# A change to a kernel

A Trainium2 kernel in raw Bass for eight cores. Each change is traced through the code before it is run; then its result is given, and at the end why.

## The inputs

From the reference program:

~~~python
kernel_name = 'mk_seq_preln_d1_jaxref_1024_e91f5b'
~~~

The reference program's inputs, by name, type and shape, before any split over the cores:

~~~text
L0_attn_x: float32 [8, 2048, 1024]
L0_attn_time_decay: float32 [1024]
L0_attn_time_first: float32 [1024]
L0_attn_time_mix_k: float32 [1, 1, 1024]
L0_attn_time_mix_v: float32 [1, 1, 1024]
L0_attn_time_mix_r: float32 [1, 1, 1024]
L0_attn_W_key: float32 [1024, 1024]
L0_attn_W_value: float32 [1024, 1024]
L0_attn_W_receptance: float32 [1024, 1024]
L0_attn_W_output: float32 [1024, 1024]
L0_ffn_router_w: float32 [1024, 16]
L0_ffn_router_bias: float32 [16]
L0_ffn_expert_gate_w: float32 [15, 1024, 512]
L0_ffn_expert_up_w: float32 [15, 1024, 512]
L0_ffn_expert_down_w: float32 [15, 512, 1024]
L0_ffn_conv_w: float32 [512, 1024, 3]
L0_ffn_shared_up_w: float32 [1024, 512]
L0_ffn_shared_down_w: float32 [512, 1024]
~~~

## The kernel

This version passes the check below. Parts that the changes do not touch are left out, as marked.

~~~python
import numpy as np
import concourse.bass as bass
import concourse.mybir as mybir
from concourse.bass_utils import run_bass_kernel_spmd
from contextlib import ExitStack
F32 = mybir.dt.float32
BF16 = mybir.dt.bfloat16
I32 = mybir.dt.int32
U32 = mybir.dt.uint32
AF = mybir.ActivationFunctionType
OP = mybir.AluOpType
AX = mybir.AxisListType
B, T, C = 8, 2048, 1024
CC = 8
NT = T // 128
NCH = 4
NU = NCH * CC
NE = 15
I = 512
ICC = 4
EPS = 1e-5
CAP = 320
NS = NE * CAP
PASSES = -(-T // CAP)
TOKTILES = [(o, min(128, CAP - o)) for o in range(0, CAP, 128)]
NTT = len(TOKTILES)
NCOL = NE * NTT
NTAB = 128 * NCOL
S_LAST = NCH - 1
NW = 4
CASTED = (2, 3, 5, 6, 8, 9, 11, 12, 14)
CAST_UNITS = range(6, 24)
NY = 6
WO_AT = {1: [(0, 0)], 2: [(0, 1)], 3: [(1, 0)], 4: [(1, 1)], 5: [(2, 0), (2, 1)], 6: [(3, 0)], 7: [(3, 1)]}
class Done:
    def __init__(self, sem, ms, px):
        self.sem, self.ms, self.px, self.v = sem, ms, px, 0
    def __call__(self, inst, key=None):
        inst.then_inc(self.sem, 1)
        self.v += 1
        if key is not None:
            self.ms[self.px + ":" + key] = self.v
def stages():
    s = lambda q, ic: (("S", q), ic)
    out = [("ln2", 11), ("g", s(0, 0)), ("T2", 11), ("u", s(0, 0)), ("lg", 2),
           ("g", s(0, 1)), ("wo", 12), ("u", s(0, 1)), ("rk", 2),
           ("g", s(0, 2)), ("wo", 13), ("ln2", 12), ("u", s(0, 2)),
           ("g", s(0, 3)), ("wo", 14), ("ln2", 13), ("T2", 12), ("u", s(0, 3)),
           ("g", s(1, 0)), ("wo", 15), ("ln2", 14), ("T2", 13), ("u", s(1, 0)),
           ("g", s(1, 1)), ("ln2", 15), ("T2", 14), ("u", s(1, 1)), ("sd", 0),
           ("g", s(1, 2)), ("T2", 15), ("sd", 1), ("u", s(1, 2)), ("lg", 3),
           ("g", s(1, 3)), ("sd", 2), ("rk", 3), ("u", s(1, 3)), ("sd", 3),
           ("g", s(2, 0)), ("sd", 4), ("u", s(2, 0)), ("sd", 5),
           ("g", s(2, 1)), ("sd", 6), ("u", s(2, 1)), ("sd", 7),
           ("g", s(2, 2)), ("u", s(2, 2)), ("g", s(2, 3)), ("u", s(2, 3)),
           ("g", s(3, 0)), ("sd", 8), ("u", s(3, 0)), ("sd", 9),
           ("g", s(3, 1)), ("sd", 10), ("u", s(3, 1)), ("sd", 11),
           ("g", s(3, 2)), ("u", s(3, 2)), ("g", s(3, 3)), ("T", 0), ("u", s(3, 3))]
    for e in range(NE):
        for ic in range(ICC):
            out += [("g", (("E", e), ic)), ("u", (("E", e), ic))]
            if e == 0:
                out.append(("sd", 12 + ic))
        if e + 1 < NE:
            out.append(("T", e + 1))
        out.append(("dn", e))
    return out
def build_one(ms, rec):
    nc = bass.Bass("TRN2", target_bir_lowering=False)
    def MS(key):
        return 1 if rec else ms[key]
    def dram(name, shape, dt=F32, kind="ExternalInput"):
        return nc.dram_tensor(name, shape, dt, kind=kind)
# ... lines 74 to 81 left out
    ew_d = dram("ew", [NE, 128, 3 * 4096])
    cw_d = dram("cw", [ICC, 128, 24 * 128])
    su_d = dram("su", [128, ICC * C])
    sd_d = dram("sd", [128, ICC * C])
    rw_d = dram("rw", [128, CC * 16])
    wb_d = dram("wb_d", [len(CASTED), 128, 3 * 4096], BF16, "Internal")
    ln2_d = dram("ln2_d", [T + CAP, C], BF16, "Internal")
    l2T_d = dram("l2T_d", [NCH, 128, CC * 528], BF16, "Internal")
    tab_d = dram("tab_d", [NTAB + 2 * T, 2], F32, "Internal")
# ... lines 91 to 93 left out
    BASE = 16512
    pos = [BASE]
    def place(name, shape, dt, off=None):
        n = int(np.prod(shape[1:])) * (2 if dt == BF16 else 4)
        if off is None:
            off = pos[0]
            pos[0] += -(-n // 32) * 32
        return nc.alloc_sbuf_tensor_at(name, shape, dt, offset=off), off
    wqkv, o_a = place("wqkv", [128, CC, 3, CC, 128], BF16)
    mix0, o_m0 = place("mix0", [128, 3, CC, 512], BF16)
    mix1, o_m1 = place("mix1", [128, 3, CC, 512], BF16)
    mix = [mix0, mix1]
    wo, o_b = place("wo_sb", [128, CC, C], BF16)
# ... lines 107 to 112 left out
    xr1, _ = place("xr1", [128, C], F32)
    xr = [xr0, xr1]
    ln1tok, _ = place("ln1tok", [128, C], BF16)
    x1r0, o_x1 = place("x1r0", [128, C], F32)
    x1r1, _ = place("x1r1", [128, C], F32)
# ... lines 118 to 120 left out
    PQ1, _ = place("PQ1", [128, 2, 516], F32)
    PQ = [PQ0, PQ1]
    EV = [place(f"EV{i}", [128, 2, 512], F32)[0] for i in range(2)]
    DN, _ = place("DN", [128, 2, 512], F32)
    par, _ = place("par_sb", [128, 40], F32)
    cst, _ = place("cst_sb", [128, 80], F32)
    tri, _ = place("tri_sb", [128, 384], BF16)
    rwS, _ = place("rw_sb", [128, CC, 16], BF16)
    ewt, _ = place("ewt", [128, CC], F32)
    eut, _ = place("eut", [128, CC], F32)
    epst, _ = place("epst", [128, 1], F32)
    car, _ = place("car", [128, CC, 2], F32)
# ... lines 133 to 135 left out
    lg, _ = place("lg", [128, 4, 16], F32)
    m8, _ = place("m8", [128, 4, 8], F32)
    i8, _ = place("i8", [128, 4, 8], U32)
    oh, _ = place("oh", [128, 4, 2, 16], F32)
    ohr, _ = place("ohr", [128, 4, 2, 16], F32)
    ohb, _ = place("ohb", [128, 4, 16], BF16)
    dl, _ = place("dl", [128, 4, 20], F32)
    cnt, _ = place("cnt", [128, 16], F32)
    ssum, _ = place("ssum", [128, 4], F32)
    okt, _ = place("okt", [128, NT, 2], F32)
    kpt, _ = place("kpt", [128, NT, 2], F32)
    slt, _ = place("slt", [128, NT, 2], F32)
    ef, _ = place("ef", [128, NT, 2], F32)
    rk, _ = place("rk", [128, NT, 2], F32)
    tks, _ = place("tks", [128, NT, 2, 2], F32)
    rowi, _ = place("rowi", [128, NT, 2], I32)
    w15, _ = place("w15", [128, NT], F32)
    flg, _ = place("flg", [128, 1], F32)
    flg_i, _ = place("flg_i", [128, 1], I32)
    assert pos[0] <= 212863, pos[0]
    w_off = [o_a + 24576, o_m1, o_m0, o_a]
    wt = [place(f"wt{j}", [128, 3 * 4096], BF16, w_off[j])[0] for j in range(NW)]
    cwS = [place(f"cwS{ic}", [128, 24, 128], BF16, o_m0 + 6144 * ic)[0] for ic in range(ICC)]
    suS, _ = place("suS", [128, ICC, CC, 128], BF16, o_a)
    sdS, _ = place("sdS", [128, ICC, C], BF16, o_a + 8192)
    xg = [place(f"xg{j}", [128, NTT, C], BF16, o_b + 6144 * j)[0] for j in range(2)]
    l2r = [place(f"l2r{j}", [128, C], BF16, o_b + 12288 + 2048 * j)[0] for j in range(2)]
    lnS = [place("lnS0", [128, CC, 528], BF16, o_lt)[0], place("lnS1", [128, CC, 528], BF16, o_x)[0]]
    hS = [place(f"hS{j}", [128, ICC, 512], BF16, o_y0 + 4096 * j)[0] for j in range(2)]
    hE = [place(f"hE{j}", [128, ICC, CAP], BF16, o_y1 + 2560 * j)[0] for j in range(2)]
    tabS, _ = place("tabS", [128, NCOL, 2], F32, o_y1 + 5120)
    idxS, _ = place("idxS", [128, NCOL], I32, o_y1 + 5632)
# ... lines 168 to 171 left out
    fbs, _ = place("fbs", [128, CAP], F32, o_m1)
    fby = [place(f"fby{j}", [128, C], F32, o_m1 + 2048 + 4096 * j)[0] for j in range(3)]
    fbl, _ = place("fbl", [128, C], BF16, o_m1 + 14336)
    fbx = [place(f"fbx{j}", [128, C], F32, o_a + 4096 * j)[0] for j in range(3)]
    fidx, _ = place("fidx", [128, 2, NT], I32, o_a + 12288)
    fidx1, _ = place("fidx1", [128, NT], I32, o_a + 12416)
    fwm, _ = place("fwm", [128, NT, 2], F32, o_a + 12480)
    fz, _ = place("fz", [128, C], F32, o_a + 16384)
    TM = lambda b, cc: par[:, 16 + 8 * b + cc:17 + 8 * b + cc]
    IOTA = cst[:, 0:16]
    RB = cst[:, 16:32]
    TOK = cst[:, 32:48]
    DUMP = cst[:, 48:80].rearrange("p (t k) -> p t k", k=2)
    TRI = tri[:, 0:128]
    ONES = tri[:, 128:256]
    EYE = tri[:, 256:384]
# ... lines 188 to 190 left out
    def lns(q):
        return ln2T if q == S_LAST else lnS[q % 2]
    def xsrc(g):
        return x1r[g - 2] if g in (2, 3) else xr[g % 2]
    def w_gu(e, ic, j):
        return wt[e % NW][:, (2 * ic + j) * C:(2 * ic + j + 1) * C].rearrange("p (k o) -> p k o", k=CC)
    def w_dn(e):
        return wt[e % NW][:, 8192:12288].rearrange("p (k o) -> p k o", k=ICC)
    plan = stages()
    gn = {}
    for what, a in plan:
        if what == "g":
            gn[a] = len(gn)
    with ExitStack() as st:
        sem = lambda n: st.enter_context(nc.semaphore(n))
        ps = st.enter_context(nc.psum_tensor("ps", [128, 8, 512], F32))
        pt = [ps[:, 6 + j, :].bitcast(BF16).rearrange("p (k t) -> p k t", k=CC) for j in range(2)]
        s_pe, s_dv, s_sc, s_pl = sem("s_pe"), sem("s_dv"), sem("s_sc"), sem("s_pl")
# ... lines 209 to 217 left out
        s_cw = [sem(f"s_cw{i}") for i in range(ICC)]
        s_su, s_sd = sem("s_su"), sem("s_sd")
        s_wb = [sem(f"s_wb{i}") for i in range(len(CASTED))]
        s_ew = [[sem(f"s_ew{j}_{p}") for p in range(3)] for j in range(NW)]
        s_eb = [[sem(f"s_eb{j}_{p}") for p in range(3)] for j in range(NW)]
        s_ls = [sem(f"s_ls{i}") for i in range(2)]
        s_l2r = [sem(f"s_l2r{i}") for i in range(2)]
        s_t0, s_tb, s_tab, s_z = sem("s_t0"), sem("s_tb"), sem("s_tab"), sem("s_z")
# ... lines 226 to 228 left out
        PE, DV, SC, PL = Done(s_pe, ms, "t"), Done(s_dv, ms, "v"), Done(s_sc, ms, "s"), Done(s_pl, ms, "p")
        def ytile(e, j):
            return e * NTT + j
        def w_here(eng, e, p):
            nth = len([f for f in range(e % NW, e + 1, NW) if (f in CASTED) == (e in CASTED)])
            eng.wait_ge((s_eb if e in CASTED else s_ew)[e % NW][p], 16 * nth)
        def acc_no(what, a):
            return acc_order.index((what, a))
        acc_order = []
        for what, a in plan:
            if what == "sd":
                acc_order.append(("sd", a))
            if what == "dn":
                acc_order += [("dn", ytile(a, j)) for j in range(NTT)]
        def ring_free(eng, n):
            if n >= NY:
                eng.wait_ge(s_acc[n % NY], 16 * (n // NY))
            elif n >= 4:
                eng.wait_ge(s_pe, MS(f"t:u{gn[(('S', 1), ICC - 1)]}"))
        def acc_all(eng, n):
            for r in range(NY):
                k = (n - r + NY - 1) // NY
                if k > 0:
                    eng.wait_ge(s_acc[r], 16 * k)
        main = ExitStack()
        blk = main.enter_context(nc.Block())
        @blk.tensor
        def _(t):
# ... lines 257 to 274 left out
            def turn1(g):
                t.wait_ge(s_sc, MS(f"s:ln1n{g}"))
                if g >= 1:
                    t.wait_ge(s_dv, MS(f"v:l1t{g - 1}"))
                else:
                    t.wait_ge(s_tri, 16)
                for kc in range(CC):
                    mm = t.transpose(pt[0][:, kc, :], ln1tok[:, 128 * kc:128 * (kc + 1)], EYE)
                PE(mm, f"T1_{g}")
            def turn2(g):
                c, i = g // 4, g % 4
                t.wait_ge(s_sc, MS(f"s:ln2n{g}"))
                if g >= 1:
                    t.wait_ge(s_sc, MS(f"s:l2t{g - 1}"))
                for kc in range(CC):
                    mm = t.transpose(pt[1][:, kc, :], ln2tok[g % 2][:, 128 * kc:128 * (kc + 1)], EYE)
                PE(mm, f"T2_{g}")
            def wo_half(g, h):
                c, i = g // 4, g % 4
                if g == 0 and h == 0:
                    t.wait_ge(s_wo, 16)
                if i == 0 and h == 0:
                    t.wait_ge(s_dv, MS(f"v:y{8 * c + 7}"))
                if g >= 1:
                    t.wait_ge(s_dv, MS(f"v:x1_{g - 1}_{h}"))
                for kc in range(CC):
                    mm = t.matmul(ps[:, 4 + h, :], yT[c % 2][:, kc, 128 * i:128 * (i + 1)],
                                  wo[:, kc, 512 * h:512 * (h + 1)], start=(kc == 0), stop=(kc == CC - 1))
                PE(mm, f"wo{g}_{h}")
            def logits(c):
                if c == 0:
                    t.wait_ge(s_rw, 16)
                t.wait_ge(s_sc, MS(f"s:l2t{4 * c + 3}"))
                t.wait_ge(s_dv, MS(f"v:rkf{c - 1}" if c >= 1 else "v:l1t15"))
                for i in range(4):
                    for kc in range(CC):
                        mm = t.matmul(ps[:, 6, 16 * i:16 * (i + 1)], ln2T[:, kc, 16 + 128 * i:144 + 128 * i],
                                      rwS[:, kc, :], start=(kc == 0), stop=(kc == CC - 1))
                PE(mm, f"lg{c}")
            def ranks(c):
                t.wait_ge(s_dv, MS(f"v:oh{c}"))
                for i in range(4):
                    for j in range(i):
                        t.matmul(ps[:, 6, 16 * i:16 * (i + 1)], ONES, ohb[:, j, :], start=(j == 0), stop=False)
                    t.matmul(ps[:, 6, 16 * i:16 * (i + 1)], TRI, ohb[:, i, :], start=(i == 0), stop=True)
                for j in range(4):
                    mm = t.matmul(ps[:, 6, 64:80], ONES, ohb[:, j, :], start=(j == 0), stop=(j == 3))
                PE(mm, f"rk{c}")
            def gate(a):
# ... lines 324 to 332 left out
                if kind == "S":
                    if q == 0:
                        t.wait_ge(s_cw[ic], 16)
                    if ic == 0 and q < S_LAST:
                        t.wait_ge(s_ls[q % 2], 16 * (q // 2 + 1))
# ... lines 338 to 352 left out
            def up(a):
# ... lines 354 to 363 left out
                for kc in range(CC):
# ... lines 365 to 367 left out
                    else:
                        mm = t.matmul(ps[:, pu, 0:CAP], w_gu(q, ic, 1)[:, kc, :], xgT[q % 2][:, kc, :],
                                      start=(kc == 0), stop=(kc == CC - 1))
                PE(mm, f"u{n}")
            def shared_down(g):
                c, i = g // 4, g % 4
                if g == 0:
                    t.wait_ge(s_sd, 16)
                    t.wait_ge(s_dv, MS("v:x1_15_1"))
                else:
                    t.wait_ge(s_dv, MS(f"v:so{g - 1}"))
                t.wait_ge(s_dv, MS(f"v:h{gn[(('S', c), ICC - 1)]}"))
                for h in range(2):
                    for kc in range(ICC):
                        mm = t.matmul(ps[:, 4 + h, :], hS[c % 2][:, kc, 128 * i:128 * (i + 1)],
                                      sdS[:, kc, 512 * h:512 * (h + 1)], start=(kc == 0), stop=(kc == ICC - 1))
                PE(mm, f"sd{g}")
            def turn_rows(e):
                t.wait_ge(s_xg[e % 2], 16 * NTT * (e // 2 + 1))
                for j, (o, w) in enumerate(TOKTILES):
                    q = ytile(e, j)
                    if q == 0:
                        t.wait_ge(s_dv, MS(f"v:rkf{S_LAST}"))
                    elif q == 1:
                        t.wait_ge(s_sc, MS("s:l2t15"))
# ... lines 393 to 399 left out
            def down(e):
                w_here(t, e, 2)
                t.wait_ge(s_dv, MS(f"v:h{gn[(('E', e), ICC - 1)]}"))
                for j, (o, w) in enumerate(TOKTILES):
                    q = ytile(e, j)
                    for h in range(2):
                        if q == 0:
                            t.wait_ge(s_dv, MS("v:so15"))
                        elif h == 0:
                            t.wait_ge(s_sc, MS(f"s:y{q - 1}"))
                        else:
                            t.wait_ge(s_dv, MS(f"v:yo{q - 1}"))
                        for kc in range(ICC):
                            mm = t.matmul(ps[0:w, 4 + h, :], hE[e % 2][:, kc, o:o + w],
                                          w_dn(e)[:, kc, 512 * h:512 * (h + 1)],
# ... lines 415 to 456 left out
        def _(v):
            def settle():
                v.wait_ge(s_dv, DV.v)
            def stats1(g):
                v.wait_ge((s_x if g < 2 else s_x0)[g % 2], 16)
                for h in range(2):
                    DV(v.bn_stats(bns[g % 2][:, h, :], xsrc(g)[:, 512 * h:512 * (h + 1)]))
                settle()
                if g >= 2:
                    v.wait_ge(s_sc, MS(f"s:ln1n{g - 2}"))
                DV(v.bn_aggr(st1[g % 2][:, 6:8], bns[g % 2][:].rearrange("p a b -> p (a b)")), f"st{g}")
            def land1(g):
                c, i = g // 4, g % 4
                if c >= 1 and i == 0:
                    settle()
                    DV(v.tensor_copy(lnT[:, :, 15:16], lnT[:, :, 527:528]))
                v.wait_ge(s_pe, MS(f"t:T1_{g}"))
                DV(v.tensor_copy(lnT[:, :, 16 + 128 * i:144 + 128 * i], pt[0]), f"l1t{g}")
            def diff(s):
                if s >= 2:
                    v.wait_ge(s_pe, MS(f"t:r{8 * (s - 1) - 1}"))
                v.wait_ge(s_dv, MS(f"v:l1t{4 * s + 3}"))
                DV(v.tensor_tensor(mix[s % 2][:, 2], cur, prev, OP.subtract), f"diff{s}")
            def mixmul(s, b):
                settle()
                for cc in range(CC):
                    DV(v.tensor_scalar(mix[s % 2][:, b, cc, :], mix[s % 2][:, 2, cc, :], TM(b, cc), None, OP.mult))
            def mixadd(s, b):
                settle()
                DV(v.tensor_tensor(mix[s % 2][:, b], mix[s % 2][:, b], prev, OP.add), f"x{'kvr'[b]}{s}")
            def y(n):
                s, d = n // CC, n % CC
                if d == 0 and s >= 2:
                    v.wait_ge(s_pe, MS(f"t:wo{4 * (s - 2) + 3}_1"))
                v.wait_ge(s_sc, MS(f"s:rec{n}"))
                DV(v.tensor_tensor(yT[s % 2][:, d, :], DN[:, 0, :], ps[:, 2 + n % 2, :], OP.mult), f"y{n}")
            def wkv(n):
# ... lines 494 to 515 left out
                v.wait_ge(s_sc, MS(f"s:E{n}"))
                v.wait_ge(s_dv, MS(f"v:dn{n}"))
                DV(v.scalar_tensor_tensor(ps[:, 2 + p, :], ps[:, 2 + p, :], 1.0, DN[:, 1, :], OP.add, OP.mult), f"D{n}")
            def x1add(g, h):
                half = slice(512 * h, 512 * (h + 1))
                v.wait_ge(s_pe, MS(f"t:wo{g}_{h}"))
                v.wait_ge(s_x1l[g % 2], 16 * (g // 2 + 1))
                DV(v.tensor_tensor(x1r[g % 2][:, half], x1r[g % 2][:, half], ps[:, 4 + h, :], OP.add), f"x1_{g}_{h}")
            def top2(c):
                gs = slice(4 * c, 4 * c + 4)
                if c == 0:
                    v.wait_ge(s_cst, 16)
                v.wait_ge(s_pe, MS(f"t:lg{c}"))
                DV(v.tensor_tensor(lg[:], ps[:, 6, 0:64].rearrange("p (a b) -> p a b", a=4),
                                   RB.unsqueeze(1).broadcast_to([128, 4, 16]), OP.add), f"lgev{c}")
# ... lines 531 to 548 left out
            def place_rows(c):
                gs = slice(4 * c, 4 * c + 4)
                v.wait_ge(s_pe, MS(f"t:rk{c}"))
                settle()
                DV(v.tensor_tensor(lg[:], ps[:, 6, 0:64].rearrange("p (a b) -> p a b", a=4),
# ... lines 554 to 588 left out
            def hmul(a):
# ... lines 590 to 594 left out
                if kind == "S":
                    if ic == 0:
                        v.wait_ge(s_pe, MS(f"t:sd{4 * (q - 2) + 3}" if q >= 2 else "t:wo11_1"))
                    DV(v.tensor_tensor(hS[q % 2][:, ic, :], sg[n % 2][:], ps[:, pu, :], OP.mult), f"h{n}")
                else:
                    if ic == 0:
                        v.wait_ge(s_pe, MS(f"t:d{ytile(q - 2, NTT - 1)}_1" if q >= 2 else "t:wo15_1"))
                    DV(v.tensor_tensor(hE[q % 2][:, ic, :], sg[n % 2][:, 0:CAP], ps[:, pu, 0:CAP], OP.mult), f"h{n}")
            def shared_out(g):
                n = acc_no("sd", g)
                v.wait_ge(s_pe, MS(f"t:sd{g}"))
                v.wait_ge(s_l2r[g % 2], 16 * (g // 2 + 1))
                ring_free(v, n)
                DV(v.scalar_tensor_tensor(ysb[n % NY][:], l2r[g % 2][:], w15[:, g:g + 1],
                                          ps[:, 4:6, :].rearrange("p a b -> p (a b)"), OP.mult, OP.add), f"so{g}")
            def land_rows(e):
                for j, (o, w) in enumerate(TOKTILES):
                    q = ytile(e, j)
                    if q % 2 == 1:
                        v.wait_ge(s_pe, MS(f"t:T{q}"))
                        DV(v.tensor_copy(xgT[e % 2][:, :, o:o + w], pt[1][:, :, 0:w]), f"xt{q}")
            def yout(e):
                for j, (o, w) in enumerate(TOKTILES):
                    q = ytile(e, j)
                    n = acc_no("dn", q)
                    v.wait_ge(s_pe, MS(f"t:d{q}_1"))
                    ring_free(v, n)
                    DV(v.tensor_scalar(ysb[n % NY][0:w, 512:1024], ps[0:w, 5, :], tabS[0:w, q, 1:2], None, OP.mult),
                       f"yo{q}")
# ... lines 624 to 665 left out
            for what, a in plan:
# ... lines 667 to 678 left out
                        settle()
                        DV(v.tensor_copy(flg_i[:], flg[:]), "flag")
                elif what == "sd":
                    if a == 4:
                        v.wait_ge(s_tab, 16)
                        DV(v.tensor_copy(idxS[:], tabS[:, :, 0]), "idx")
                    shared_out(a)
                elif what == "T":
                    if a == 0:
                        for i in range(2):
                            v.wait_ge(s_x1s[i], 16 * 8)
# ... lines 690 to 695 left out
        def _(s_):
            def ln_stats(src, scr, junk):
                SC(s_.activation(junk, src, AF.Copy, accum_out=scr[:, 0:1]))
                s_.wait_ge(s_sc, SC.v)
                SC(s_.activation(scr[:, 1:2], scr[:, 0:1], AF.Copy, scale=-1.0 / C))
                s_.wait_ge(s_sc, SC.v)
                SC(s_.activation(junk, src, AF.Square, bias=scr[:, 1:2], accum_out=scr[:, 2:3]))
                s_.wait_ge(s_sc, SC.v)
                SC(s_.activation(scr[:, 3:4], scr[:, 2:3], AF.Ln, scale=1.0 / C, bias=epst[:]))
                s_.wait_ge(s_sc, SC.v)
                SC(s_.activation(scr[:, 4:5], scr[:, 3:4], AF.Exp, scale=-0.5))
                s_.wait_ge(s_sc, SC.v)
                SC(s_.activation(scr[:, 5:6], scr[:, 1:2], AF.Copy, scale=scr[:, 4:5]))
            def first1(g):
                scr = st1[g % 2]
                s_.wait_ge(s_dv, MS(f"v:st{g}"))
                SC(s_.activation(scr[:, 3:4], scr[:, 7:8], AF.Ln, bias=epst[:]))
                SC(s_.activation(scr[:, 1:2], scr[:, 6:7], AF.Copy, scale=-1.0))
                s_.wait_ge(s_sc, SC.v - 1)
                SC(s_.activation(scr[:, 4:5], scr[:, 3:4], AF.Exp, scale=-0.5))
                s_.wait_ge(s_sc, SC.v)
                SC(s_.activation(scr[:, 5:6], scr[:, 1:2], AF.Copy, scale=scr[:, 4:5]))
            def stat1(g):
                s_.wait_ge(s_x[g % 2], 16 * ((g - 4) // 2 + 2))
                s_.wait_ge(s_pe, MS(f"t:T1_{g - 1}"))
                ln_stats(xr[g % 2][:], st1[g % 2], ln1tok[:])
            def norm1(g):
                s_.wait_ge(s_sc, SC.v)
                if g >= 1:
                    s_.wait_ge(s_pe, MS(f"t:T1_{g - 1}"))
                SC(s_.activation(ln1tok[:], xsrc(g)[:], AF.Identity, scale=st1[g % 2][:, 4:5], bias=st1[g % 2][:, 5:6]),
                   f"ln1n{g}")
            def stat2(g):
                s_.wait_ge(s_dv, MS(f"v:x1_{g}_1"))
                if g == 0:
                    s_.wait_ge(s_z, 16 * NTT)
                if g >= 2:
                    s_.wait_ge(s_pe, MS(f"t:T2_{g - 2}"))
                    s_.wait_ge(s_l2s[g % 2], 16 * (g // 2))
                ln_stats(x1r[g % 2][:], st2[g % 2], ln2tok[g % 2][:])
            def norm2(g):
                s_.wait_ge(s_sc, SC.v)
                SC(s_.activation(ln2tok[g % 2][:], x1r[g % 2][:], AF.Identity, scale=st2[g % 2][:, 4:5],
                                 bias=st2[g % 2][:, 5:6]), f"ln2n{g}")
            def land2(g):
                c, i = g // 4, g % 4
                if i == 0 and c >= 1:
                    s_.wait_ge(s_l2T, 16 * c)
                    s_.wait_ge(s_pe, MS(f"t:lg{c - 1}"))
                    s_.wait_ge(s_sc, SC.v)
                    SC(s_.activation(ln2T[:, :, 14:16], ln2T[:, :, 526:528], AF.Copy))
                if g == 0:
                    s_.wait_ge(s_dv, MS("v:halo"))
                s_.wait_ge(s_pe, MS(f"t:T2_{g}"))
                SC(s_.activation(ln2T[:, :, 16 + 128 * i:144 + 128 * i], pt[1], AF.Copy), f"l2t{g}")
            def st_ln2(g):
                s_.wait_ge(s_sc, MS(f"s:ln2n{g}"))
                s_.dma_start(ln2_d[128 * g:128 * (g + 1), :], ln2tok[g % 2][:]).then_inc(s_l2s[g % 2], 16)
            def st_l2T(c):
                s_.wait_ge(s_sc, MS(f"s:l2t{4 * c + 3}"))
                s_.dma_start(l2T_d[c], ln2T[:].rearrange("p k t -> p (k t)")).then_inc(s_l2T, 16)
            def ex_k(n):
                if n >= 2:
                    s_.wait_ge(s_dv, MS(f"v:dn{n - 2}"))
                s_.wait_ge(s_pe, MS(f"t:k{n}"))
                SC(s_.activation(EV[n % 2][:, 1, :], ps[:, 0, :], AF.Exp), f"e{n}")
            def ex_r(n):
                s_.wait_ge(s_pe, MS(f"t:r{n}"))
                SC(s_.activation(ps[:, 2 + n % 2, :], ps[:, 2 + n % 2, :], AF.Exp, scale=-1.0), f"E{n}")
            def rec_(n):
                s_.wait_ge(s_dv, MS(f"v:D{n}"))
                SC(s_.activation(ps[:, 2 + n % 2, :], ps[:, 2 + n % 2, :], AF.Ln))
                s_.wait_ge(s_sc, SC.v)
                SC(s_.activation(ps[:, 2 + n % 2, :], ps[:, 2 + n % 2, :], AF.Exp, scale=-1.0), f"rec{n}")
            def rex(c):
                s_.wait_ge(s_dv, MS(f"v:dl{c}"))
                SC(s_.activation(dl[:, :, 0:17], dl[:, :, 0:17], AF.Exp), f"rex{c}")
            def silu(a):
                n = gn[a]
                if n == 0:
                    s_.wait_ge(s_dv, MS("v:y31"))
                s_.wait_ge(s_pe, MS(f"t:g{n}"))
                if n >= 2:
                    s_.wait_ge(s_dv, MS(f"v:h{n - 2}"))
                w = 512 if a[0][0] == "S" else CAP
                SC(s_.activation(sg[n % 2][:, 0:w], ps[:, 2 * (n % 2), 0:w], AF.Silu), f"si{n}")
            def land_rows(e):
                for j, (o, w) in enumerate(TOKTILES):
                    q = ytile(e, j)
                    if q % 2 == 0:
                        s_.wait_ge(s_pe, MS(f"t:T{q}"))
                        SC(s_.activation(xgT[e % 2][:, :, o:o + w], pt[0][:, :, 0:w], AF.Copy), f"xt{q}")
            def yout(e):
                for j, (o, w) in enumerate(TOKTILES):
                    q = ytile(e, j)
                    n = acc_no("dn", q)
                    s_.wait_ge(s_pe, MS(f"t:d{q}_0"))
                    ring_free(s_, n)
                    SC(s_.activation(ysb[n % NY][0:w, 0:512], ps[0:w, 4, :], AF.Copy, scale=tabS[0:w, q, 1:2]), f"y{q}")
# ... lines 795 to 863 left out
        def _(g_):
            pieces = [(k, p) for k in range(len(CASTED)) for p in range(3)]
            def to_bf16(m):
                k, p = pieces[m]
                g_.dma_start(wb_d[k][:, 4096 * p:4096 * (p + 1)], ew_d[CASTED[k]][:, 4096 * p:4096 * (p + 1)]
                             ).then_inc(s_wb[k], 16)
            def carry(n):
                d, p = n % CC, n % 2
                g_.wait_ge(s_dv, MS(f"v:dn{n}"))
                PL(g_.tensor_copy(car[:, d, :].unsqueeze(2), PQ[p][:, :, 512:513]), f"co{n}")
                if CC <= n + 2 < NU:
                    g_.wait_ge(s_pl, MS(f"p:co{n + 2 - CC}"))
                    PL(g_.tensor_copy(PQ[p][:, :, 0:1], car[:, (n + 2) % CC, :].unsqueeze(2)), f"ci{n + 2}")
            def table(c):
                g_.wait_ge(s_dv, MS(f"v:rows{c}"))
                if c == 0:
                    g_.wait_ge(s_t0, 16)
                for g in range(4 * c, 4 * c + 4):
                    for k in range(2):
                        g_.indirect_dma_start(tab_d[:], bass.IndirectOffsetOnAxis(ap=rowi[:, g, k:k + 1], axis=0),
                                              tks[:, g, k, :], None).then_inc(s_tb, 16)
            def expert_w(e):
                if e in CASTED:
                    return
                for p in range(3):
                    if e <= 1:
                        g_.wait_ge(s_pe, MS("t:r31"))
                    elif p < 2:
                        g_.wait_ge(s_pe, MS(f"t:u{gn[(('E', e - NW), 2 * p + 1)]}"))
                    else:
                        g_.wait_ge(s_pe, MS(f"t:d{ytile(e - NW, NTT - 1)}_1"))
                    g_.dma_start(wt[e % NW][:, 4096 * p:4096 * (p + 1)], ew_d[e][:, 4096 * p:4096 * (p + 1)]
                                 ).then_inc(s_ew[e % NW][p], 16)
            def rows_in(e):
                if e == 0:
                    g_.wait_ge(s_dv, MS("v:idx"))
                    g_.wait_ge(s_pe, MS("t:wo15_1"))
                    for i in range(2):
                        g_.wait_ge(s_l2s[i], 16 * 8)
                if e >= 2:
                    g_.wait_ge(s_pe, MS(f"t:T{ytile(e - 2, NTT - 1)}"))
                for j, (o, w) in enumerate(TOKTILES):
                    q = ytile(e, j)
                    g_.indirect_dma_start(xg[e % 2][0:w, j, :], None, ln2_d[:],
                                          bass.IndirectOffsetOnAxis(ap=idxS[0:w, q:q + 1], axis=0)
                                          ).then_inc(s_xg[e % 2], 16)
            def shared_add(g):
                n = acc_no("sd", g)
                if g == 0:
                    for i in range(2):
                        g_.wait_ge(s_x1s[i], 16 * 8)
                g_.wait_ge(s_dv, MS(f"v:so{g}"))
                g_.dma_start(out_d[128 * g:128 * (g + 1), :], ysb[n % NY][:], accum_op=OP.add).then_inc(s_acc[n % NY], 16)
            def rows_add(e):
                acc_all(g_, acc_no("dn", ytile(e, 0)))
                for j, (o, w) in enumerate(TOKTILES):
                    q = ytile(e, j)
                    n = acc_no("dn", q)
                    g_.wait_ge(s_sc, MS(f"s:y{q}"))
                    g_.wait_ge(s_dv, MS(f"v:yo{q}"))
                    g_.indirect_dma_start(out_d[:], bass.IndirectOffsetOnAxis(ap=idxS[0:w, q:q + 1], axis=0),
                                          ysb[n % NY][0:w, :], None, compute_op=OP.add).then_inc(s_acc[n % NY], 16)
            g_.dma_start(tri[:], tri_d[:]).then_inc(s_tri, 16)
            for i in range(2):
# ... lines 928 to 933 left out
            for n in range(NU):
# ... lines 935 to 938 left out
                if n == 5:
                    g_.dma_start(wo[:].rearrange("p k o -> p (k o)"), wo_d[:]).then_inc(s_wo, 16)
                if n in CAST_UNITS:
                    to_bf16(m)
                    m += 1
                if n == 24:
                    g_.wait_ge(s_pe, MS("t:r23"))
                    for ic in range(ICC):
                        g_.dma_start(cwS[ic][:].rearrange("p k o -> p (k o)"), cw_d[ic]).then_inc(s_cw[ic], 16)
                if n == 27:
                    g_.wait_ge(s_pe, MS("t:r26"))
                    g_.dma_start(suS[:].rearrange("p i k o -> p (i k o)"), su_d[:]).then_inc(s_su, 16)
                    g_.dma_start(sdS[:].rearrange("p k o -> p (k o)"), sd_d[:]).then_inc(s_sd, 16)
                if n < NU - CC:
                    carry(n)
                elif n < NU - 2:
                    carry(n)
                if s >= 2 and d == 7:
                    table(s - 2)
            expert_w(0)
            expert_w(1)
            for what, a in plan:
                if what == "rk":
                    table(a)
                elif what == "sd":
                    shared_add(a)
                    if a == 5:
                        rows_in(0)
                        rows_in(1)
                    if m < len(pieces):
                        to_bf16(m)
                        m += 1
                elif what == "T":
                    if a + 2 < NE:
                        rows_in(a + 2)
                elif what == "dn":
                    rows_add(a)
                    if a + NW < NE:
                        expert_w(a + NW)
            acc_all(g_, len(acc_order))
        @blk.sync
        def _(sy):
            def ld_x(g):
                if g in (2, 3):
                    sy.dma_start(x1r[g - 2][:], x_d[128 * g:128 * (g + 1), :]).then_inc(s_x0[g - 2], 16)
                    return
                if g >= 4:
                    sy.wait_ge(s_sc, MS(f"s:ln1n{g - 2 if g >= 6 else g - 4}"))
                sy.dma_start(xr[g % 2][:], x_d[128 * g:128 * (g + 1), :]).then_inc(s_x[g % 2], 16)
            def ld_x1(g):
                if g < 2:
                    sy.wait_ge(s_sc, MS(f"s:ln1n{g + 2}"))
                else:
                    sy.wait_ge(s_x1s[g % 2], 16 * (g // 2))
                    sy.wait_ge(s_sc, MS(f"s:ln2n{g - 2}"))
                sy.dma_start(x1r[g % 2][:], x_d[128 * g:128 * (g + 1), :]).then_inc(s_x1l[g % 2], 16)
            def st_x1(g):
                sy.wait_ge(s_dv, MS(f"v:x1_{g}_1"))
                sy.dma_start(out_d[128 * g:128 * (g + 1), :], x1r[g % 2][:]).then_inc(s_x1s[g % 2], 16)
            def ld_ls(q):
                sy.wait_ge(s_l2T, 16 * (q + 1))
                if q == 0:
                    sy.wait_ge(s_dv, MS("v:xr3"))
                elif q == 1:
                    sy.wait_ge(s_sc, MS("s:ln1n15"))
                    sy.wait_ge(s_pe, MS("t:T1_15"))
                else:
                    sy.wait_ge(s_pe, MS(f"t:u{gn[(('S', q - 2), ICC - 1)]}"))
                sy.dma_start(lnS[q % 2][:].rearrange("p k t -> p (k t)"), l2T_d[q]).then_inc(s_ls[q % 2], 16)
            def ld_l2r(g):
                if g >= 2:
                    sy.wait_ge(s_dv, MS(f"v:so{g - 2}"))
                else:
                    sy.wait_ge(s_pe, MS("t:wo15_1"))
                sy.dma_start(l2r[g % 2][:], ln2_d[128 * g:128 * (g + 1), :]).then_inc(s_l2r[g % 2], 16)
            def expert_w(e):
                if e not in CASTED:
                    return
                sy.wait_ge(s_wb[CASTED.index(e)], 16 * 3)
                for p in range(3):
                    if e < NW:
                        sy.wait_ge(s_pe, MS(f"t:u{gn[(('S', S_LAST), ICC - 1)]}"))
                        if e == 3:
                            sy.wait_ge(s_pe, MS("t:sd15"))
                    elif p < 2:
                        sy.wait_ge(s_pe, MS(f"t:u{gn[(('E', e - NW), 2 * p + 1)]}"))
                    else:
                        sy.wait_ge(s_pe, MS(f"t:d{ytile(e - NW, NTT - 1)}_1"))
                    sy.dma_start(wt[e % NW][:, 4096 * p:4096 * (p + 1)],
                                 wb_d[CASTED.index(e)][:, 4096 * p:4096 * (p + 1)]).then_inc(s_eb[e % NW][p], 16)
            for g in range(4):
                ld_x(g)
            sy.dma_start(par[:], par_d[:]).then_inc(s_par, 16)
# ... lines 1032 to 1073 left out
            ld_ls(2)
            ld_l2r(0)
            ld_l2r(1)
            ld_l2r(2)
            ld_l2r(3)
            ld_l2r(4)
            sy.wait_ge(s_tb, 16 * 2 * NT)
            sy.wait_ge(s_pe, MS("t:wo15_1"))
            sy.dma_start(tabS[:].rearrange("p a c -> p (a c)"),
                         tab_d[0:NTAB, :].rearrange("(p a) c -> p (a c)", p=128)).then_inc(s_tab, 16)
            for g in range(5, NT):
                ld_l2r(g)
            for e in range(2, NE):
                expert_w(e)
        main.close()
        def landed(eng, s_dma, n):
            eng.wait_ge(s_dma, 16 * n)
            if s_dma is s_fg:
                eng.dma_reset(range(s_dma.num, s_dma.num + 1))
            eng.sem_clear(s_dma)
            nc.all_engine_barrier()
# ... lines 1095 to 1115 left out
        with nc.If(most > CAP):
# ... lines 1117 to 1126 left out
            with nc.Fori(0, PASSES - 1):
# ... lines 1128 to 1132 left out
                for g in range(NT):
                    nc.gpsimd.dma_start(fbl[:], ln2_d[128 * g:128 * (g + 1), :]).then_inc(s_fg, 16)
                    landed(nc.gpsimd, s_fg, 1)
                    for k in range(2):
                        rows = fidx[:, 0, g:g + 1] if k == 0 else fidx1[:, g:g + 1]
                        nc.gpsimd.indirect_dma_start(
                            xg_d[:], bass.IndirectOffsetOnAxis(ap=rows, axis=0),
                            fbl[:], None).then_inc(s_fg, 16)
                        landed(nc.gpsimd, s_fg, 1)
                for e in range(NE):
                    nc.gpsimd.dma_start(wt[0][:], ew_d[e]).then_inc(s_fg, 16)
                    nc.sync.dma_start_transpose(xgT[0][:], xg_d[CAP * e:CAP * (e + 1), :]).then_inc(s_fs, 16)
                    landed(nc.sync, s_fs, 1)
# ... lines 1146 to 1187 left out
def build():
    ms = {}
    build_one(ms, True)
    return build_one(ms, False)
# ... lines 1192 to 1229 left out
def kernel(**inputs):
    nc = build()
    in_maps = make_in_maps(inputs)
    res = run_bass_kernel_spmd(nc, in_maps, core_ids=list(range(B)))
    return np.ascontiguousarray(
        np.stack([res.results[b]["out"][0:T] for b in range(B)], axis=0)).astype(np.float32)
~~~

## The check

Each version is built for the chip and then run in the instruction-level simulator with its race detector on. The run must end, and the outputs must be finite and agree with the reference within bounds. A version can fail by a data race, a semaphore race, a deadlock, NaN or inf, wrong values, a read of memory that it has not written, or a refusal by the build. The simulator fills memory that was never written with NaN and refuses most reads of bytes that still belong to an earlier tile.

## Change 1, to the kernel above

~~~diff
--- before.py
+++ after.py
@@ -28,8 +28,9 @@
 NTAB = 128 * NCOL
 S_LAST = NCH - 1
 NW = 4
-CASTED = (2, 3, 5, 6, 8, 9, 11, 12, 14)
-CAST_UNITS = range(6, 24)
+BUF = [0, 1, 0, 1, 0, 1, 0, 1, 0, 1, 2, 0, 3, 1, 2]
+CASTED = (3, 5, 7, 9, 11, 13)
+CAST_UNITS = [n for n in range(6, 24) if n % 3 != 2]
 NY = 6
 WO_AT = {1: [(0, 0)], 2: [(0, 1)], 3: [(1, 0)], 4: [(1, 1)], 5: [(2, 0), (2, 1)], 6: [(3, 0)], 7: [(3, 1)]}
 class Done:
@@ -42,25 +43,24 @@
             self.ms[self.px + ":" + key] = self.v
 def stages():
     s = lambda q, ic: (("S", q), ic)
-    out = [("ln2", 11), ("g", s(0, 0)), ("T2", 11), ("u", s(0, 0)), ("lg", 2),
-           ("g", s(0, 1)), ("wo", 12), ("u", s(0, 1)), ("rk", 2),
-           ("g", s(0, 2)), ("wo", 13), ("ln2", 12), ("u", s(0, 2)),
-           ("g", s(0, 3)), ("wo", 14), ("ln2", 13), ("T2", 12), ("u", s(0, 3)),
-           ("g", s(1, 0)), ("wo", 15), ("ln2", 14), ("T2", 13), ("u", s(1, 0)),
-           ("g", s(1, 1)), ("ln2", 15), ("T2", 14), ("u", s(1, 1)), ("sd", 0),
-           ("g", s(1, 2)), ("T2", 15), ("sd", 1), ("u", s(1, 2)), ("lg", 3),
-           ("g", s(1, 3)), ("sd", 2), ("rk", 3), ("u", s(1, 3)), ("sd", 3),
-           ("g", s(2, 0)), ("sd", 4), ("u", s(2, 0)), ("sd", 5),
-           ("g", s(2, 1)), ("sd", 6), ("u", s(2, 1)), ("sd", 7),
-           ("g", s(2, 2)), ("u", s(2, 2)), ("g", s(2, 3)), ("u", s(2, 3)),
-           ("g", s(3, 0)), ("sd", 8), ("u", s(3, 0)), ("sd", 9),
-           ("g", s(3, 1)), ("sd", 10), ("u", s(3, 1)), ("sd", 11),
-           ("g", s(3, 2)), ("u", s(3, 2)), ("g", s(3, 3)), ("T", 0), ("u", s(3, 3))]
+    out = [("ln2", 11), ("g", s(0, 0)), ("wo", 12), ("T2", 11), ("u", s(0, 0)),
+           ("wo", 13), ("ln2", 12), ("lg", 2), ("g", s(0, 1)), ("ln2", 13), ("T2", 12), ("u", s(0, 1)),
+           ("rk", 2), ("wo", 14), ("T2", 13), ("g", s(0, 2)), ("ln2", 14), ("wo", 15), ("u", s(0, 2)),
+           ("ln2", 15), ("T2", 14), ("g", s(0, 3)), ("T2", 15), ("u", s(0, 3)), ("lg", 3),
+           ("g", s(1, 0)), ("rk", 3), ("u", s(1, 0)), ("sd", 0),
+           ("g", s(1, 1)), ("sd", 1), ("u", s(1, 1)), ("sd", 2), ("idx", 0),
+           ("g", s(1, 2)), ("sd", 3), ("u", s(1, 2)), ("g", s(1, 3)), ("u", s(1, 3)), ("T", 0)]
     for e in range(NE):
         for ic in range(ICC):
             out += [("g", (("E", e), ic)), ("u", (("E", e), ic))]
             if e == 0:
-                out.append(("sd", 12 + ic))
+                out.append(("sd", 4 + ic))
+            if ic == 1 and e in (4, 5):
+                out += [("sd", 2 * e), ("sd", 2 * e + 1)]
+            if ic == 1 and e in (8, 9):
+                out += [("sd", 2 * e - 4), ("sd", 2 * e - 3)]
+        if e < 8:
+            out += [("g", s(2 + e // 4, e % 4)), ("u", s(2 + e // 4, e % 4))]
         if e + 1 < NE:
             out.append(("T", e + 1))
         out.append(("dn", e))
@@ -153,11 +153,11 @@
     flg, _ = place("flg", [128, 1], F32)
     flg_i, _ = place("flg_i", [128, 1], I32)
     assert pos[0] <= 212863, pos[0]
-    w_off = [o_a + 24576, o_m1, o_m0, o_a]
+    w_off = [o_m0, o_m1, o_a, o_a + 24576]
     wt = [place(f"wt{j}", [128, 3 * 4096], BF16, w_off[j])[0] for j in range(NW)]
-    cwS = [place(f"cwS{ic}", [128, 24, 128], BF16, o_m0 + 6144 * ic)[0] for ic in range(ICC)]
-    suS, _ = place("suS", [128, ICC, CC, 128], BF16, o_a)
-    sdS, _ = place("sdS", [128, ICC, C], BF16, o_a + 8192)
+    cwS = [place(f"cwS{ic}", [128, 24, 128], BF16, o_a + 6144 * ic)[0] for ic in range(ICC)]
+    suS, _ = place("suS", [128, ICC, CC, 128], BF16, o_a + 24576)
+    sdS, _ = place("sdS", [128, ICC, C], BF16, o_a + 24576 + 8192)
     xg = [place(f"xg{j}", [128, NTT, C], BF16, o_b + 6144 * j)[0] for j in range(2)]
     l2r = [place(f"l2r{j}", [128, C], BF16, o_b + 12288 + 2048 * j)[0] for j in range(2)]
     lnS = [place("lnS0", [128, CC, 528], BF16, o_lt)[0], place("lnS1", [128, CC, 528], BF16, o_x)[0]]
@@ -193,9 +193,9 @@
     def xsrc(g):
         return x1r[g - 2] if g in (2, 3) else xr[g % 2]
     def w_gu(e, ic, j):
-        return wt[e % NW][:, (2 * ic + j) * C:(2 * ic + j + 1) * C].rearrange("p (k o) -> p k o", k=CC)
+        return wt[BUF[e]][:, (2 * ic + j) * C:(2 * ic + j + 1) * C].rearrange("p (k o) -> p k o", k=CC)
     def w_dn(e):
-        return wt[e % NW][:, 8192:12288].rearrange("p (k o) -> p k o", k=ICC)
+        return wt[BUF[e]][:, 8192:12288].rearrange("p (k o) -> p k o", k=ICC)
     plan = stages()
     gn = {}
     for what, a in plan:
@@ -230,8 +230,33 @@
         def ytile(e, j):
             return e * NTT + j
         def w_here(eng, e, p):
-            nth = len([f for f in range(e % NW, e + 1, NW) if (f in CASTED) == (e in CASTED)])
-            eng.wait_ge((s_eb if e in CASTED else s_ew)[e % NW][p], 16 * nth)
+            nth = len([f for f in range(e + 1) if BUF[f] == BUF[e] and (f in CASTED) == (e in CASTED)])
+            eng.wait_ge((s_eb if e in CASTED else s_ew)[BUF[e]][p], 16 * nth)
+        def w_free(eng, e, p):
+            f = max([f for f in range(e) if BUF[f] == BUF[e]], default=None)
+            if f is None:
+                if BUF[e] < 2:
+                    eng.wait_ge(s_pe, MS("t:r23" if BUF[e] == 0 else "t:r31"))
+                else:
+                    eng.wait_ge(s_pe, MS(f"t:u{gn[(('S', S_LAST), ICC - 1)]}"))
+                    if BUF[e] == 3:
+                        eng.wait_ge(s_pe, MS("t:sd15"))
+            elif p < 2:
+                eng.wait_ge(s_pe, MS(f"t:u{gn[(('E', f), 2 * p + 1)]}"))
+            else:
+                eng.wait_ge(s_pe, MS(f"t:d{ytile(f, NTT - 1)}_1"))
+        def w_next(what, a):
+            if what == "u" and a == (("S", S_LAST), ICC - 1):
+                return [(BUF.index(2), p) for p in range(3)]
+            if what == "sd" and a == NT - 1:
+                return [(BUF.index(3), p) for p in range(3)]
+            if what == "u" and a[0][0] == "E" and a[1] % 2 == 1:
+                e, p = a[0][1], a[1] // 2
+            elif what == "dn":
+                e, p = a, 2
+            else:
+                return []
+            return [(f, p) for f in range(e + 1, NE) if BUF[f] == BUF[e]][0:1]
         def acc_no(what, a):
             return acc_order.index((what, a))
         acc_order = []
@@ -250,6 +275,8 @@
                 k = (n - r + NY - 1) // NY
                 if k > 0:
                     eng.wait_ge(s_acc[r], 16 * k)
+        def acc_rows(eng, n):
+            acc_all(eng, max([m + 1 for m in range(n) if acc_order[m][0] == "dn"], default=0))
         main = ExitStack()
         blk = main.enter_context(nc.Block())
         @blk.tensor
@@ -679,10 +706,10 @@
                         settle()
                         DV(v.tensor_copy(flg_i[:], flg[:]), "flag")
                 elif what == "sd":
-                    if a == 4:
-                        v.wait_ge(s_tab, 16)
-                        DV(v.tensor_copy(idxS[:], tabS[:, :, 0]), "idx")
                     shared_out(a)
+                elif what == "idx":
+                    v.wait_ge(s_tab, 16)
+                    DV(v.tensor_copy(idxS[:], tabS[:, :, 0]), "idx")
                 elif what == "T":
                     if a == 0:
                         for i in range(2):
@@ -882,18 +909,12 @@
                     for k in range(2):
                         g_.indirect_dma_start(tab_d[:], bass.IndirectOffsetOnAxis(ap=rowi[:, g, k:k + 1], axis=0),
                                               tks[:, g, k, :], None).then_inc(s_tb, 16)
-            def expert_w(e):
+            def expert_w(e, p):
                 if e in CASTED:
                     return
-                for p in range(3):
-                    if e <= 1:
-                        g_.wait_ge(s_pe, MS("t:r31"))
-                    elif p < 2:
-                        g_.wait_ge(s_pe, MS(f"t:u{gn[(('E', e - NW), 2 * p + 1)]}"))
-                    else:
-                        g_.wait_ge(s_pe, MS(f"t:d{ytile(e - NW, NTT - 1)}_1"))
-                    g_.dma_start(wt[e % NW][:, 4096 * p:4096 * (p + 1)], ew_d[e][:, 4096 * p:4096 * (p + 1)]
-                                 ).then_inc(s_ew[e % NW][p], 16)
+                w_free(g_, e, p)
+                g_.dma_start(wt[BUF[e]][:, 4096 * p:4096 * (p + 1)], ew_d[e][:, 4096 * p:4096 * (p + 1)]
+                             ).then_inc(s_ew[BUF[e]][p], 16)
             def rows_in(e):
                 if e == 0:
                     g_.wait_ge(s_dv, MS("v:idx"))
@@ -912,6 +933,7 @@
                 if g == 0:
                     for i in range(2):
                         g_.wait_ge(s_x1s[i], 16 * 8)
+                acc_rows(g_, n)
                 g_.wait_ge(s_dv, MS(f"v:so{g}"))
                 g_.dma_start(out_d[128 * g:128 * (g + 1), :], ysb[n % NY][:], accum_op=OP.add).then_inc(s_acc[n % NY], 16)
             def rows_add(e):
@@ -942,39 +964,43 @@
                     to_bf16(m)
                     m += 1
                 if n == 24:
-                    g_.wait_ge(s_pe, MS("t:r23"))
-                    for ic in range(ICC):
-                        g_.dma_start(cwS[ic][:].rearrange("p k o -> p (k o)"), cw_d[ic]).then_inc(s_cw[ic], 16)
-                if n == 27:
-                    g_.wait_ge(s_pe, MS("t:r26"))
+                    for p in range(3):
+                        expert_w(0, p)
+                if 25 <= n <= 28:
+                    g_.wait_ge(s_pe, MS(f"t:r{n - 1}"))
+                    g_.dma_start(cwS[n - 25][:].rearrange("p k o -> p (k o)"), cw_d[n - 25]).then_inc(s_cw[n - 25], 16)
+                if n == 30:
+                    g_.wait_ge(s_pe, MS("t:r29"))
                     g_.dma_start(suS[:].rearrange("p i k o -> p (i k o)"), su_d[:]).then_inc(s_su, 16)
-                    g_.dma_start(sdS[:].rearrange("p k o -> p (k o)"), sd_d[:]).then_inc(s_sd, 16)
                 if n < NU - CC:
                     carry(n)
                 elif n < NU - 2:
                     carry(n)
                 if s >= 2 and d == 7:
                     table(s - 2)
-            expert_w(0)
-            expert_w(1)
+            g_.wait_ge(s_pe, MS("t:r30"))
+            g_.dma_start(sdS[:].rearrange("p k o -> p (k o)"), sd_d[:]).then_inc(s_sd, 16)
+            for p in range(3):
+                expert_w(1, p)
             for what, a in plan:
                 if what == "rk":
                     table(a)
                 elif what == "sd":
                     shared_add(a)
-                    if a == 5:
-                        rows_in(0)
-                        rows_in(1)
-                    if m < len(pieces):
-                        to_bf16(m)
-                        m += 1
+                elif what == "idx":
+                    rows_in(0)
+                    rows_in(1)
                 elif what == "T":
                     if a + 2 < NE:
                         rows_in(a + 2)
                 elif what == "dn":
                     rows_add(a)
-                    if a + NW < NE:
-                        expert_w(a + NW)
+                elif what == "u" and a[0][0] == "S" and m < len(pieces):
+                    g_.wait_ge(s_pe, MS(f"t:u{gn[a]}"))
+                    to_bf16(m)
+                    m += 1
+                for e, p in w_next(what, a):
+                    expert_w(e, p)
             acc_all(g_, len(acc_order))
         @blk.sync
         def _(sy):
@@ -1011,21 +1037,13 @@
                 else:
                     sy.wait_ge(s_pe, MS("t:wo15_1"))
                 sy.dma_start(l2r[g % 2][:], ln2_d[128 * g:128 * (g + 1), :]).then_inc(s_l2r[g % 2], 16)
-            def expert_w(e):
+            def expert_w(e, p):
                 if e not in CASTED:
                     return
                 sy.wait_ge(s_wb[CASTED.index(e)], 16 * 3)
-                for p in range(3):
-                    if e < NW:
-                        sy.wait_ge(s_pe, MS(f"t:u{gn[(('S', S_LAST), ICC - 1)]}"))
-                        if e == 3:
-                            sy.wait_ge(s_pe, MS("t:sd15"))
-                    elif p < 2:
-                        sy.wait_ge(s_pe, MS(f"t:u{gn[(('E', e - NW), 2 * p + 1)]}"))
-                    else:
-                        sy.wait_ge(s_pe, MS(f"t:d{ytile(e - NW, NTT - 1)}_1"))
-                    sy.dma_start(wt[e % NW][:, 4096 * p:4096 * (p + 1)],
-                                 wb_d[CASTED.index(e)][:, 4096 * p:4096 * (p + 1)]).then_inc(s_eb[e % NW][p], 16)
+                w_free(sy, e, p)
+                sy.dma_start(wt[BUF[e]][:, 4096 * p:4096 * (p + 1)],
+                             wb_d[CASTED.index(e)][:, 4096 * p:4096 * (p + 1)]).then_inc(s_eb[BUF[e]][p], 16)
             for g in range(4):
                 ld_x(g)
             sy.dma_start(par[:], par_d[:]).then_inc(s_par, 16)
@@ -1074,17 +1092,16 @@
             ld_ls(2)
             ld_l2r(0)
             ld_l2r(1)
-            ld_l2r(2)
-            ld_l2r(3)
-            ld_l2r(4)
-            sy.wait_ge(s_tb, 16 * 2 * NT)
-            sy.wait_ge(s_pe, MS("t:wo15_1"))
-            sy.dma_start(tabS[:].rearrange("p a c -> p (a c)"),
-                         tab_d[0:NTAB, :].rearrange("(p a) c -> p (a c)", p=128)).then_inc(s_tab, 16)
-            for g in range(5, NT):
-                ld_l2r(g)
-            for e in range(2, NE):
-                expert_w(e)
+            for what, a in plan:
+                if what == "sd" and a + 2 < NT:
+                    ld_l2r(a + 2)
+                elif what == "idx":
+                    sy.wait_ge(s_tb, 16 * 2 * NT)
+                    sy.wait_ge(s_pe, MS("t:wo15_1"))
+                    sy.dma_start(tabS[:].rearrange("p a c -> p (a c)"),
+                                 tab_d[0:NTAB, :].rearrange("(p a) c -> p (a c)", p=128)).then_inc(s_tab, 16)
+                for e, p in w_next(what, a):
+                    expert_w(e, p)
         main.close()
         def landed(eng, s_dma, n):
             eng.wait_ge(s_dma, 16 * n)
~~~

### Trace

1. The diff, in order:
   - Constants: `BUF` replaces `e % NW`, `CASTED` shrinks to six experts, and `CAST_UNITS` to 12 units.
   - `stages()`: `wo`, `T2` and `ln2` move earlier. S(2,*) and S(3,*) move inside experts 0 to 7. `sd` 4-7 go into E0, 8-11 into E4/E5 and 12-15 into E8/E9. An `idx` stage is new.
   - Offsets: `wt` slots are permuted, `cwS` moves onto `wqkv`, and `suS` and `sdS` move within it.
   - `w_gu`, `w_dn`, `w_here`, and new `w_free`, `w_next`, `acc_rows`.
   - DVE: the `idx` copy leaves `sd` 4 for its own stage.
   - Pool: `expert_w(e, p)`, `acc_rows` in `shared_add`, new load points for `cwS`, `suS` and `sdS`, and casts on S `u` stages.
   - Sync: `expert_w(e, p)`, with the `l2r`, `tabS` and weight loads driven by the plan.
   - The hunks jump from `acc_rows`, before the tensor block, to the DVE plan loop. `shared_down`, `turn_rows` and `down` are therefore unchanged.

2. Cast count. `range(6, 24)` without n % 3 == 2 gives 12 units, so m = 12. `pieces` has 6·3 = 18 entries. The remaining six go out at the first six S `u` stages, each waiting for `t:u{gn[a]}`. Twelve S units lie in experts or before them beyond what is needed, and all 18 get issued. The first casted expert, 3, needs pieces 0-2, which go out early. `s_wb` reaches 48 per expert, as `16 * 3` asks.

3. Does the new placement overwrite live `wqkv` bytes? One d-slice of `wqkv` is 3·8·128·2 = 6144 bytes.
   - `cwS[0]` covers slice 0 and is loaded at n = 25 after `t:r24`, which is unit s = 3, d = 0. `cwS[3]` is loaded at n = 28 after `r27`, d = 3.
   - `suS` covers 24576-32768, slices 4 and 5, after `r29` (d = 5). `sdS` covers 32768-40960, slices 5 and 6, after `r30`.
   - Each slice is released by its last unit, taking r as the unit's last projection (`unit` is partly left out). The earlier code used the same kind of `r` milestones to release buffers.

4. Expert slots, first occupants. E0 takes slot 0, `o_m0`, 24576 bytes, which is exactly `mix0`. `w_free` waits for `r23`, the last unit of s = 2, and s = 3 uses `mix1`. E1 takes `mix1` after `r31`. Slots 2 and 3 are first used by experts 10 and 12. Their waits are u of S(3,3), plus `t:sd15` for slot 3. The regions hold `cwS` and `suS`/`sdS`, so those releases cover them.

5. Can Pool stop before the experts? At n = 25 it waits for `r24`, having issued carry(24), which put out ci26. PE's r24 needs no later carry. The `rk` 2 table follows casts that wait for u0 and u1, and neither depends on a table.

6. Is the reordered front of the plan satisfiable?
   - `wo` 13 needs x1 tile 13, and `ld_x1(13)` waits for `ln2n11`, the plan's first stage. `wo` 14 needs `ln2n12`, placed before it, and `wo` 15 needs `ln2n13`, also before it.
   - `T2` 12 lands after `t:lg2`, and `lg` 2 precedes it. `ln2` 14 waits for `T2_12`, and `ln2` 15 for `T2_13`; both come earlier.
   - `lg` 3 follows `T2` 15 and `rkf2`.
   - No cycle appears in the printed lines.

7. The `idx` stage. Sync meets `sd` 0, 1, 2 first and issues `ld_l2r(2..4)`, waiting for so0, so1 and so2. All are ahead of `idx` on DVE. Then comes `s_tb >= 16*32` = 512, filled by the four `table` calls of 8 scatters each, the last at `rk` 3. `v:idx` then opens `rows_in(0)`, and T 0 follows. The data has a writer before each read.

8. Unit numbers: S(0,*) 0-3, S(1,*) 4-7, E0 8-11, S(2,0) 12, E1 13-16. `hS[0]` is rewritten by h12 after `t:sd3`, whose stage precedes E0. `sd` 4-7 wait for h7 and the chain so3 to so6. `ring_free` for n = 4, 5 waits for u7, and n = 6, 7 wait for `s_acc[0]` and `s_acc[1]` at 16, supplied by `shared_add(0)` and `(1)`. These stages can all finish. `gate` and the region of `xgT` are partly left out.

9. Next stage in E0: after S(2,0) and T 1 comes `("dn", 0)`. What does PE wait for there? In `down`, with e = 0, j = 0: `if q == 0: t.wait_ge(s_dv, MS("v:so15"))`. In the old plan `sd` 15 was appended at E0's ic = 3, just before dn 0, so the milestone lay behind PE. In the new plan (14, 15) come from `if ic == 1 and e in (8, 9): out += [("sd", 2 * e - 4), ("sd", 2 * e - 3)]` with e = 9. `("sd", 15)` thus lies nine experts after dn 0.

10. Could `s_dv` reach that value some other way? `MS("v:so15")` is DVE's running count `self.v` when `shared_out(15)` is recorded, and DVE walks the same plan. `shared_out(15)` waits for `t:sd15`. PE signals that only from `shared_down(15)`, which lies behind the blocked `down(0)` in PE's own stream. DVE itself stops sooner: at dn 0, `yout` waits for `t:d0_1`, the second matmul group of the tile PE never starts. The Trainium skill's overview states that each engine has its own instruction stream and meets the others only through semaphores, so nothing lets PE skip the wait. PE waits on DVE and DVE waits on PE, whatever the timing.

11. A second place in the same functions. `shared_down(8)` in E4 writes banks 4 and 5 and waits only for so7 and h27. DVE issues h27 before yo9 to yo11, so nothing printed there holds the matmul until ACT's y11 has read bank 4 and yo11 bank 5. The Trainium skill's PSUM page calls two engines on one bank and quadrant a collision. The missing wait is a possible race, but it sits behind dn 0 and is never reached. Similarly, `down` at q = 12 names y11/yo11 rather than the so9 that came between, though it too lies past the stop.

12. `w_next`, `BUF.index` (10 and 12) and the short-circuit on `a[0][0]` raise no Python error for integer `a`, and all MS keys are recorded on the first pass. The build should therefore complete its trace.

13. Weighing. The stages up to dn 0 close in the printed lines. The bank 4/5 hazard is only possible, and later. The unchanged `v:so15` wait in `down(0)` is certain on every schedule and comes first: the tensor queue stops, DVE stops on `d0_1`, and the remaining engines drain into waits. The forecast is a deadlock.

Verdict before the run: it deadlocks (chance of passing: 2 in 100).

### Result

The version deadlocked.

~~~text
DeadlockException: Deadlock detected!
simulate(): machine quiescent with 5 timeline(s) still parked — deadlock:
  Core 0: PE waits for DVE, DVE waits for PE.
  The program has branches, so an instruction said to be still to come may never run.
  Core 0: PE is stuck at I-2359 (EventSemaphore, just before kernel.py:440): s_dv (Sem101) is 550 and must be >= 638. DVE I-5715 (TensorScalarPtr, kernel.py:649) would add 1, but comes 2 instructions after I-5713, where DVE is stuck; 134 more instructions would add to it.
  Core 0: DVE is stuck at I-5713 (EventSemaphore, just before kernel.py:649): s_pe (Sem100) is 208 and must be >= 210. PE I-2363 (Matmult, kernel.py:440) would add 1, but comes 4 instructions after I-2359, where PE is stuck; 262 more instructions would add to it.
  Core 0: ACT is stuck at I-7040 (EventSemaphore, just before kernel.py:821): s_pe (Sem100) is 208 and must be >= 209. PE I-2363 (Matmult, kernel.py:440) would add 1, but comes 4 instructions after I-2359, where PE is stuck; 262 more instructions would add to it.
  Core 0: SP is stuck at I-8311 (EventSemaphore, just before kernel.py:1045): s_pe (Sem100) is 208 and must be >= 218. PE I-2363 (Matmult, kernel.py:440) would add 1, but comes 4 instructions after I-2359, where PE is stuck; 262 more instructions would add to it.
  Core 0: PL is stuck at I-7709 (EventSemaphore, just before kernel.py:946): s_sc (Sem102) is 386 and must be >= 387. ACT I-7042 (Activation, kernel.py:821) would add 1, but comes 2 instructions after I-7040, where ACT is stuck; 127 more instructions would add to it.
~~~

## Trying a fix

Steps 9 and 10 found this fault: PE's I-2359 needs s_dv 638, the `v:so15` of `down(0)`, while s_dv is 550 and DVE, stopped in `yout`, needs s_pe 210. Each user of banks 4 and 5 should wait for its predecessor in `acc_order`.

~~~diff
--- before.py
+++ after.py
@@ -276,4 +276,12 @@
                 if k > 0:
                     eng.wait_ge(s_acc[r], 16 * k)
+        def bank_free(eng, n, h):
+            what, a = acc_order[n - 1]
+            if what == "sd":
+                eng.wait_ge(s_dv, MS(f"v:so{a}"))
+            elif h == 0:
+                eng.wait_ge(s_sc, MS(f"s:y{a}"))
+            else:
+                eng.wait_ge(s_dv, MS(f"v:yo{a}"))
         def acc_rows(eng, n):
             acc_all(eng, max([m + 1 for m in range(n) if acc_order[m][0] == "dn"], default=0))
@@ -403,5 +411,6 @@
                     t.wait_ge(s_dv, MS("v:x1_15_1"))
                 else:
-                    t.wait_ge(s_dv, MS(f"v:so{g - 1}"))
+                    for h in range(2):
+                        bank_free(t, acc_no("sd", g), h)
                 t.wait_ge(s_dv, MS(f"v:h{gn[(('S', c), ICC - 1)]}"))
                 for h in range(2):
@@ -431,10 +440,5 @@
                     q = ytile(e, j)
                     for h in range(2):
-                        if q == 0:
-                            t.wait_ge(s_dv, MS("v:so15"))
-                        elif h == 0:
-                            t.wait_ge(s_sc, MS(f"s:y{q - 1}"))
-                        else:
-                            t.wait_ge(s_dv, MS(f"v:yo{q - 1}"))
+                        bank_free(t, acc_no("dn", q), h)
                         for kc in range(ICC):
                             mm = t.matmul(ps[0:w, 4 + h, :], hE[e % 2][:, kc, o:o + w],
~~~

`down(0)` now waits for so7, `shared_down(8)` for y11 and yo11, and tile 12 for the last shared tile before it. Every awaited milestone lies earlier in the one plan, so no new cycle arises, and SBUF space is unchanged. The remaining risk is a second fault beyond dn 0, in left-out parts of `gate` or in the placement of `xgT` beside the late S(2,*) and S(3,*) units. Chance of passing: 77 in 100.

The patched version passed the check.

The run confirms that the cycle at dn 0 is gone and that no fault shows behind it; the patched version was not run on a chip. The patch cures the fault and keeps the whole change. Before an sd that follows a dn it takes both bank waits ahead of the first half, slightly earlier than bank 5 needs. The hand-overs at sd 8 and tile 12 were not tested alone.

## Why change 1 failed

The rule is in the code: `down(0)` waited for a fixed milestone, `v:so15`, as the previous user of banks 4 and 5. A wait is satisfiable only if its milestone does not itself depend on the waiter. In the original passing kernel `("sd", 12 + ic)` in E0 put sd 15 just before dn 0, so the same line was both satisfiable and the right hand-over.

A chip would hang too. The rule comes from the code and the message; the Trainium skill lists an unsatisfiable set of semaphore waits as a cause of hangs. The chip was not run.

The trace in hindsight. The forecast of a deadlock was right. Steps 9 and 10 decided it, and the message confirms both engines and both waits. One side count is false. Step 2: "Twelve S units lie in experts or before them beyond what is needed": there are sixteen, eight before E0 and eight inside experts, and six are needed. Its conclusion that all 18 pieces go out stands. Steps 3, 5 and 8 lean partly on left-out lines of `unit` and `gate`; the run got past those places. Step 11's second fault was never reached in a run. The patched version lacks it: sd 8 now waits for y11 and yo11, and dn tile 12 for so9. The tile 12 part was probably no hazard: `down(4)` already waited for h31, the product of the last E4 unit, and DVE comes to so9 before h31 if it takes each `hmul` in plan order. The DVE lines that call `hmul` are left out, so this is inferred.

To carry over. When a schedule list is reordered, recheck each wait that names the previous user of a PSUM bank or another buffer, whether by a fixed milestone such as `so15` or by an index such as `so{g - 1}`. The new order may put that milestone behind the waiter, or put another user in between.
